# A change to a kernel

A Trainium2 kernel in raw Bass. Each change is traced through the code before it is run; then its result is given, and at the end why.

## The inputs

From the reference program:

~~~python
kernel_name = 'mk_cond_seq_d4_seqx_r8_e497c7'
~~~

The reference program's inputs, by name, type and shape:

~~~text
x: float32 [4, 256, 128]
cond_1024: float32 [4, 128]
mask_BxSxSx11_ik0: int32 [4, 256, 256, 11]
L0_cond_W_mod: float32 [128, 768]
L0_cond_b_mod: float32 [768]
L0_cond_W_qkv: float32 [128, 3072]
L0_cond_W_out: float32 [1024, 128]
L0_cond_b_out: float32 [128]
L0_cond_W1: float32 [128, 512]
L0_cond_b1: float32 [512]
L0_cond_W2: float32 [512, 128]
L0_cond_b2: float32 [128]
L1_cond_W_self: float32 [128, 256]
L1_cond_b_self: float32 [128]
L1_cond_w_bias: float32 [11]
L1_cond_b_bias: float32 []
L1_cond_Wq: float32 [2, 128, 128]
L1_cond_bq: float32 [2, 128]
L1_cond_Wk: float32 [2, 128, 128]
L1_cond_bk: float32 [2, 128]
L1_cond_Wout: float32 [2, 16, 8, 128]
L1_cond_bout: float32 [2, 128]
L2_cond_ln_g: float32 [128]
L2_cond_ln_b: float32 [128]
L2_cond_Wg: float32 [128, 128]
L2_cond_bg: float32 [128]
L2_cond_Wb: float32 [128, 128]
L2_cond_bb: float32 [128]
L2_cond_Wqkv: float32 [384, 128]
L2_cond_bqkv: float32 [384]
L2_cond_Wp: float32 [128, 128]
L2_cond_bp: float32 [128]
L2_cond_W1: float32 [512, 128]
L2_cond_b1: float32 [512]
L2_cond_W2: float32 [128, 512]
L2_cond_b2: float32 [128]
L3_cond_Wqkv: float32 [128, 384]
L3_cond_Wproj: float32 [128, 128]
L3_cond_bproj: float32 [128]
L3_cond_W1: float32 [128, 512]
L3_cond_b1: float32 [512]
L3_cond_W2: float32 [512, 128]
L3_cond_b2: float32 [128]
L3_cond_g1: float32 [128]
L3_cond_be1: float32 [128]
L3_cond_g2: float32 [128]
L3_cond_be2: float32 [128]
L3_cond_Wada: float32 [128, 768]
L3_cond_bada: float32 [768]
~~~

## The kernel

This version passes the check below. Parts that the changes do not touch are left out, as marked.

~~~python
import math
from contextlib import ExitStack
import concourse.bass as bass
from concourse import mybir
ALU = mybir.AluOpType
ACT = mybir.ActivationFunctionType
AX_X = mybir.AxisListType.X
F32 = mybir.dt.float32
BF16 = mybir.dt.bfloat16
I32 = mybir.dt.int32
B, T, D = 4, 256, 128
ROOMS = 2
H_ROOMS = 3
NT = T // 128
H = 16
DH0 = 64
DH = D // H
FF = 512
FC = FF // 128
NG, NL = 20, 11
NEG = -9000000000000000.0
MASKED = -1.0e30
EPS = 1e-5
# ... lines 24 to 27 left out
VEC_COLS = dict(mods=14, b_out0=1, b2_0=1, b1_0=4, b_self=1, bq1=2, bk1=2, bout1=2,
                ln_g=1, ln_b=1, bq2=1, bk2=1, bp=1, bproj=1, b2_3=1, b1_3=4, g1=1, be1=1, g2=1, be2=1, cond=4)
def columns(widths):
    at, out = 0, {}
    for name, n in widths.items():
        out[name] = (at, at + n)
        at += n
    return out, at
# ... lines 36 to 39 left out
VEC_AT, VEC_N = columns(VEC_COLS)
(SC0A, SH0A, G0A, GB0A, SC0B, SH0B, G0B, GB0B, SC2, SH2, G2, GB2,
 SC3A, SH3A, G3A, GB3A, SC3B, SH3B, G3B, GB3B) = range(20)
MODS = 20
GH = 4
GROUPS = H // GH
ST_LAG = GH + 2
PV_LAG = ST_LAG + 2
O_LAG = PV_LAG + 1
STEPS = H + O_LAG + 1
PT_RING = 3
STACK_ROWS = 9 * DH
W_PARTS = 4
SHIFT_ROW = 96
PT_LATE_RING = PT_RING + 4
SUM_RING = 4
PV_GROUP = {0: 2, 2: 4, 3: 4}
EXP_LN_SET = "natural_log_exp_and_others"
GELU_SET = "gelu_and_others"
PARTS = 3
COPIES = PARTS * DH
HEADS_PER_O = {0: 2, 2: 4, 3: 4}
EXP_SCALE = {0: float(DH0) ** -0.5, 2: 1.0, 3: float(DH) ** -0.5}
# ... lines 63 to 68 left out
ATTENTIONS = [(layer, b) for layer in (0, 2, 3) for b in range(B)]
HEAVY = [phase for layer, b in ATTENTIONS for phase in ([("gv", b)] if layer == 0 else []) + [("attention", layer, b)]]
FEEDS = {"0b": ("mlp", 0), "2a": ("qkv", 2), "3a": ("qkv", 3), "3b": ("mlp", 3)}
NEEDS = {"0b": ("project", 0), "2a": ("layer1",), "2b": ("project", 2), "3a": ("norm", "2b"), "3b": ("project", 3)}
def urgency(phase):
    name, *args = phase
    if name == "norm" and args[0] == "0a":
        return 0 if args[1] < ROOMS else 4
    if name in ("project", "norm") and args[0] != "3b":
        return {"project": 1, "2b": 2, "2a": 3, "3a": 3, "0b": 5}[name if name == "project" else args[0]]
    return {"edges": 6, "late mods": 7, "layer1": 5, "norm": 8, "qkv": 9, "mlp": 9}[name]
LIGHT = sorted([("late mods",)] + [(name, b) for name in ("edges", "layer1") for b in range(B)]
# ... lines 81 to 83 left out
FM_TICK = 6
Y_TICK = 2
PROJECT_CHUNKS = {0: [(0, 3), (3, 6), (6, 8)], 2: [(0, 2), (2, 3), (3, 4)], 3: [(0, 2), (2, 3), (3, 4)]}
PROJECT_EARLY = 2
TICKS = {"late mods": 2, "norm": FM_TICK + 2, "edges": 8, "gv": H // 2 + 2 * NT + 1, "attention": 2 * STEPS, "project": len(PROJECT_CHUNKS[0]) + 1,
         "mlp": Y_TICK + 2, "layer1": L1_START + L1_TICKS, "qkv": 5}
STACK_TICKS = 12
EXTRA_EVERY = 4
U_BASE = {a: H * n for n, a in enumerate(ATTENTIONS)}
G_BASE = {a: GROUPS * n for n, a in enumerate(ATTENTIONS)}
O_BASE = {a: sum(H // HEADS_PER_O[x[0]] for x in ATTENTIONS[:n]) for n, a in enumerate(ATTENTIONS)}
FIRST_LATE = B * H
FIRST_LATE_G = B * GROUPS
def pt_slot(u):
    return u % PT_RING if u < FIRST_LATE else (u - FIRST_LATE + PT_RING) % PT_LATE_RING
def pt_before(u):
    return next((v for v in range(u - 1, -1, -1) if pt_slot(v) == pt_slot(u)), None)
SIDE = [("edges", b) for b in range(B)] + [("layer1", b) for b in range(B)]
def mT_step_of(layer, group):
    return GH * (group + 1) - (layer == 0)
SCORE_TICKS = 2 * H - 1
EDGE_TICKS = 24
def schedule():
    order, ticks, ended = [], {}, {}
    step = 0
    def tick(phase):
        order[-1][phase in LIGHT].append(phase)
        ticks[phase] = ticks.get(phase, 0) + 1
        if ticks[phase] == TICKS[phase[0]]:
            ended[phase] = step
    def can_start(phase):
# ... lines 115 to 117 left out
        if name == "attention":
            layer, b = args
            n = ATTENTIONS.index((layer, b))
            if n >= ROOMS and ("project", *ATTENTIONS[n - ROOMS]) not in ended:
                return False
            return ticks.get(("gv", b), 0) >= 2 if layer == 0 else ended.get(("qkv", layer, b), step) + STACK_TICKS <= step
# ... lines 124 to 142 left out
        if name == "qkv":
            n = ATTENTIONS.index(tuple(args))
            if ("late mods",) not in ended or (n > B and ("qkv", *ATTENTIONS[n - 1]) not in ended):
                return False
            if n < B + ROOMS:
                return ticks.get(("attention", *ATTENTIONS[n - ROOMS]), 0) > SCORE_TICKS
            return ("attention", *ATTENTIONS[n - H_ROOMS]) in ended
        return True
    def next_light():
        latest = next(reversed([p for p in ticks if p in LIGHT and p not in SIDE]), None)
        if latest and latest not in ended:
            return latest
        if latest and latest[0] == "norm" and latest[1] in FEEDS:
            return (*FEEDS[latest[1]], latest[2])
        return next((p for p in LIGHT if p not in ended and p not in SIDE and p[0] not in ("qkv", "mlp") and can_start(p)), None)
# ... lines 158 to 176 left out
def walk(phases, light_first=False):
    going = {}
    for heavy, light in SCHEDULE:
        once = list(dict.fromkeys(light))
        for phase in once + heavy + light[len(once):] if light_first else heavy + light:
            if phase not in going:
                name, *args = phase
                going[phase] = phases[name](*args) if name in phases else iter(())
            next(going[phase], None)
def score_heads(layer, i):
    if layer != 0:
        return [i] if i < H else []
    return [i, i + 1] if i < H and i % 2 == 0 else []
def turned_heads(layer, i):
    n = i - ST_LAG
    if layer != 0:
        return [n] if 0 <= n < H else []
    return [n, n + 1] if 0 <= n < H and n % 2 == 0 else []
def mT_step(layer, i):
    return next((g for g in range(GROUPS) if mT_step_of(layer, g) == i), None)
SCHEDULE = schedule()
LIGHT_ORDER = list(dict.fromkeys(phase for _, light in SCHEDULE for phase in light))
NORMS = [p for p in LIGHT_ORDER if p[0] == "norm"]
NORMS_TO_H = [p for p in NORMS if p[1] != "2b"]
ENDED_ORDER = list(dict.fromkeys(phase for _, light in SCHEDULE[::-1] for phase in light[::-1]))[::-1]
X_UPDATES = [p for p in ENDED_ORDER if p[0] in ("project", "mlp", "layer1") or p[:2] == ("norm", "2b")]
QKVS = [p for p in LIGHT_ORDER if p[0] == "qkv"]
MLPS = [p for p in LIGHT_ORDER if p[0] == "mlp"]
def x_before(phase):
    earlier = [p for p in ENDED_ORDER[:ENDED_ORDER.index(phase)] if p in X_UPDATES and p[-1] == phase[-1]]
    return X_UPDATES.index(earlier[-1]) + 1 if earlier else 0
def x_after(*phase):
    return X_UPDATES.index(phase) + 1
def h_after(name, b):
    return NORMS_TO_H.index(("norm", name, b)) + 1
def s_plan():
    plan = []
    def gv(b):
        plan.extend(("W", n) for n in range(W_PARTS if b == 0 else 0))
        for n in range(H // 2):
            plan.append(("G", n, b))
            yield
        for t in range(NT):
            for name in ("V by act", "V by dve"):
                plan.append((name, t, b))
                yield
    def attention(*a):
        for i in range(STEPS):
            plan.extend(("s", U_BASE[a] + h) for h in score_heads(a[0], i))
            g = mT_step(a[0], i)
            if g is not None and a[0] == 0:
                plan.append(("mT", G_BASE[a] + g))
            yield
            if g is not None and a[0] != 0:
                plan.append(("mT", G_BASE[a] + g))
            yield
    walk(dict(gv=gv, attention=attention))
    return plan
S_PLAN = s_plan()
S_BANK_OF = {key: n % 2 for n, key in enumerate(S_PLAN)}
def o_at(layer, i):
    v, n = i - O_LAG, HEADS_PER_O[layer]
    return v // n if 0 <= v < H and v % n == n - 1 else None
def work_plan():
    plan = []
    def norm(name, b):
        plan.append(("tok", name, b))
        for _ in range(FM_TICK):
            yield
        plan.append(("fm", name, b))
        yield
    def late_mods():
        plan.extend([("mods",), ("qw",)])
        yield
    def project(layer, b):
        plan.append(("proj", layer, b))
        yield
    def mlp(layer, b):
        plan.extend(("ff", layer, c, b) for c in range(2))
        for _ in range(Y_TICK):
            yield
        plan.append(("y", layer, b))
        yield
# ... lines 260 to 272 left out
    def qkv(layer, b):
        plan.append(("qk", layer, b))
        for _ in range(3):
            yield
        plan.append(("v", layer, b))
        yield
    walk({"late mods": late_mods} | dict(norm=norm, project=project, mlp=mlp, layer1=layer1, qkv=qkv))
    return plan
SIDE_KEYS = ("nz", "sf", "q1", "kv1", "y1", "s1", "wT", "qw")
WORK = work_plan()
W_BANK_OF = {key: int(key[0] in SIDE_KEYS or (key[0] == "ff" and key[2] == 1)) for key in WORK}
IN_BANK = [[key for key in WORK if W_BANK_OF[key] == n] for n in range(2)]
def cond_seq_kernel(nc, x_t, adj, w0, wqk0, w1, w2, w3, wp2, wproj3, vecs, rows, out_t):
    with ExitStack() as ctx:
        def sb(name, shape, dt=F32):
            return ctx.enter_context(nc.sbuf_tensor(name, shape, dt))
        def sem(name):
            return ctx.enter_context(nc.semaphore(name))
# ... lines 291 to 321 left out
        qk0 = big[:, :, :].rearrange("p r (c s t) -> p r c s t", c=H // 2, s=2)
        stacks = big[:, :, :].bitcast(BF16).rearrange("p r (s h t) -> p r s h t", s=2, h=H)
        room = sb("room", [128, ROOMS, NT * H * DH0])
        wqk0s = room[:, 0, :].rearrange("p (h n) -> p h n", h=H)
        v0 = room[:, :, :].rearrange("p r (t n) -> p r t n", t=NT)
        room3 = sb("room3", [128, ROOMS, H * T // 2])
        qk0b = room3[:, :, :].bitcast(BF16).rearrange("p r (c s t) -> p r c s t", c=H // 2, s=2)
        parts = room3[:, :, 0:3 * T].bitcast(BF16).rearrange("p r (n s t) -> p r n s t", s=2, n=PARTS)
        rest = room3[:, :, 3 * T:5 * T].rearrange("p r (s t) -> p r s t", s=2)
        oT = sb("oT", [128, ROOMS, 8, T])
# ... lines 332 to 365 left out
        psum = ctx.enter_context(nc.psum_tensor("psum", [128, 8, 512], F32))
        S_BANK, ST_BANK, O_BANK, W_BANK = 0, 2, 4, 6
        scratch = nc.dram_tensor("scratch", [ROOMS, 2, PARTS, DH, H * T], BF16).ap()
# ... lines 369 to 386 left out
        def col(at, name, i=0, n=1):
            return vec[:, VEC_AT[name][0] + i:VEC_AT[name][0] + i + n]
        with nc.Block() as block:
            @block.sync
            def _(sp):
                mod0 = slice(*W0_AT["mod"])
                sp.dma_start(vec[:], vecs).then_inc(first_in, 16)
                sp.dma_start(w0s[:, mod0], w0[:, mod0]).then_inc(first_in, 16)
                sp.dma_start(xT[:, 0, :], x_t[0]).then_inc(x_loaded[0], 16)
                for s in range(2):
                    sp.dma_start(wqk0s[s * DH0:(s + 1) * DH0], wqk0[:, s]).then_inc(wqk_in, 16)
                for b in range(1, B):
                    sp.dma_start(xT[:, b, :], x_t[b]).then_inc(x_loaded[b], 16)
                sp.dma_start(w0s[:, mod0.stop:], w0[:, mod0.stop:]).then_inc(w0_in, 16)
                sp.dma_start(wbias[:], rows[0:1, D:D + NL + 1].broadcast_to([128, NL + 1])).then_inc(wbias_in, 16)
                sp.dma_start(w1s[:], w1).then_inc(weights_in, 16)
                sp.dma_start(w2s[:], w2).then_inc(weights_in, 16)
                sp.dma_start(w3s[:], w3).then_inc(weights_in, 16)
                sp.dma_start(bv2[:], rows[0:1, 0:D].broadcast_to([128, D])).then_inc(weights_in, 16)
            @block.gpsimd
            def _(pool):
                done = [0]
                def step(ins):
                    done[0] += 1
                    ins.then_inc(consts_step, 1)
                    pool.wait_ge(consts_step, done[0])
# ... lines 413 to 421 left out
            def _(act):
                act.wait_ge(first_in, 32)
                nc.scalar.activation(silu[:, 0, :], col(0, "cond", 0, B), ACT.Exp, scale=-1.0).then_inc(act_exp_c, 1)
            @block.vector
            def _(dve):
                done = [0]
                def step(ins):
                    done[0] += 1
                    ins.then_inc(setup_step, 1)
                    dve.wait_ge(setup_step, done[0])
# ... lines 432 to 437 left out
                step(nc.vector.tensor_tensor(raw[:, 0:6, :], psum[:, 2, 0:6 * B].rearrange("p (c b) -> p c b", b=B),
                                             col(0, "mods", 0, 6).unsqueeze(2).broadcast_to([128, 6, B]), ALU.add))
                def block_mods(base, sc, sh, gate, bias):
                    nc.vector.tensor_scalar(mods_all[:, base, :], raw[:, sc, :], 1.0, None, ALU.add)
                    nc.vector.tensor_copy(mods_all[:, base + 1, :], raw[:, sh, :])
                    nc.vector.tensor_copy(mods_all[:, base + 2, :], raw[:, gate, :])
                    step(nc.vector.tensor_scalar(mods_all[:, base + 3, :], raw[:, gate, :], bias, None, ALU.mult))
                block_mods(SC0A, 1, 0, 2, col(0, "b_out0"))
                block_mods(SC0B, 4, 3, 5, col(0, "b2_0"))
                nc.vector.tensor_scalar(bq1s[:], col(0, "bq1", 0, 2), float(DH) ** -0.5, None, ALU.mult)
                nc.vector.tensor_tensor(bout1[:], col(0, "bout1", 0), col(0, "bout1", 1), ALU.add)
            @block.tensor
            def _(pe):
                pe.wait_ge(first_in, 32)
                pe.wait_ge(silu_ready, 1)
                for c in range(6):
                    at = W0_AT["mod"][0] + D * c
                    mm = nc.tensor.matmul(psum[:, 2, B * c:B * c + B], w0s[:, at:at + D], silu[:, 0, :],
                                          start=True, stop=True)
                mm.then_inc(mods_full, 1)
        pads_in = sem("pads_in")
        late_step = sem("late_step")
        work_full = [sem(f"work_full{i}") for i in range(2)]
        adj_loaded = [sem(f"adj_loaded{b}") for b in range(B)]
        stats_ready = sem("stats_ready")
        mv_ready = sem("mv_ready")
        lnv_ready = sem("lnv_ready")
        rstd_ready = sem("rstd_ready")
        xn_ready = sem("xn_ready")
        h_ready = sem("h_ready")
        xb_ready = sem("xb_ready")
        x_ready = sem("x_ready")
        ff_ready = sem("ff_ready")
        g_full = sem("g_full")
        v_full = sem("v_full")
        g_ready = sem("g_ready")
        gb_ready = sem("gb_ready")
        v_by_act = sem("v_by_act")
        v_by_dve = sem("v_by_dve")
        vpad_ready = sem("vpad_ready")
        part1_ready = sem("part1_ready")
        rest_ready = sem("rest_ready")
        part2_ready = sem("part2_ready")
        part3_ready = sem("part3_ready")
        part_in_dram = [sem(f"part{p}_in_dram") for p in range(PARTS)]
        stack_zero = sem("stack_zero")
        stack_sel = sem("stack_sel")
        stack_ready = sem("stack_ready")
        s_full = sem("s_full")
        max_done = sem("max_done")
        max_joined = sem("max_joined")
        negm_hi = sem("negm_hi")
        m2_ready = sem("m2_ready")
        mT_full = sem("mT_full")
        mT_ready = sem("mT_ready")
        mT_spread = sem("mT_spread")
        st_full = sem("st_full")
        pt_ready = sem("pt_ready")
        pairsum_ready = sem("pairsum_ready")
        pt_used = sem("pt_used")
        sums_ready = sem("sums_ready")
        lnsum_ready = sem("lnsum_ready")
        rden_ready = sem("rden_ready")
        o_done = sem("o_done")
        adjw_ready = sem("adjw_ready")
        cond_step = sem("cond_step")
        nz_ready = sem("nz_ready")
        sf_ready = sem("sf_ready")
        sfrep_ready = sem("sfrep_ready")
        q1_ready = sem("q1_ready")
        kbd_ready = sem("kbd_ready")
        vbd_ready = sem("vbd_ready")
        aff_masked = sem("aff_masked")
        aff_biased = sem("aff_biased")
        amax_ready = sem("amax_ready")
        aff_shifted = sem("aff_shifted")
        aff_exp = sem("aff_exp")
        asum_ready = sem("asum_ready")
        arec_ready = sem("arec_ready")
        wgt_ready = sem("wgt_ready")
        wT_ready = sem("wT_ready")
        y1_sum = sem("y1_sum")
        out_stored = sem("out_stored")
        def bank(key):
            return psum[:, W_BANK + W_BANK_OF[key], :]
        def wait_full(eng, key):
            eng.wait_ge(work_full[W_BANK_OF[key]], IN_BANK[W_BANK_OF[key]].index(key) + 1)
        read_by = {}
        def wait_free(pe, key):
            keys = IN_BANK[W_BANK_OF[key]]
            if keys.index(key):
                signal, value = read_by[keys[keys.index(key) - 1]]
                pe.wait_ge(signal, value)
        def s_bank(*key):
            return psum[:, S_BANK + S_BANK_OF[key], :]
        def wait_s_bank_free(pe, *key):
            at = S_PLAN.index(key)
            if at >= 2:
                kind, n, *b = S_PLAN[at - 2]
                if kind == "W":
                    pe.wait_ge((w_by_act, w_by_dve)[n % 2], n // 2 + 1)
                    return
                reader, of_batch = {"s": (max_done, 0), "mT": (mT_ready, 0), "G": (g_ready, H // 2),
                                    "V by act": (v_by_act, NT), "V by dve": (v_by_dve, NT)}[kind]
                pe.wait_ge(reader, n + 1 + (of_batch * b[0] if b else 0))
        def w_heads(n):
            return wqk0t[:, :, 4 * DH0 * n:4 * DH0 * (n + 1)].rearrange("p s (h d) -> p s h d", d=DH0)
        def mod(i, b):
            return mods_all[:, i, b:b + 1]
        with nc.Block() as block:
            @block.sync
            def _(sp):
                for b in range(B):
                    if b >= ROOMS:
                        sp.wait_ge(cond_step, 7 * (b - ROOMS) + 4)
                    for n in range(NT):
                        nodes = slice(n * 128, (n + 1) * 128)
                        sp.dma_start(adj_s[:, b % ROOMS, 0, n, :].rearrange("p (m l) -> p m l", l=NL),
                                     adj[b, nodes, 0:NG, :]).then_inc(adj_loaded[b], 16)
                        sp.dma_start(adj_s[:, b % ROOMS, 1, n, :].rearrange("p (m l) -> p m l", l=NL),
                                     adj[b, 0:NG, nodes, :].rearrange("m p l -> p m l")).then_inc(adj_loaded[b], 16)
                sp.wait_ge(pads_zero, 2)
                for src, dst in ((wp2, wpad[2]), (wproj3, wpad[3])):
                    by_j = src.rearrange("(g j d) n -> j d g n", g=4, j=4)
                    for j in range(4):
                        sp.dma_start(dst[32 * j:32 * j + DH, :, :], by_j[j]).then_inc(pads_in, 16)
                for a, (_, layer, b) in enumerate(QKVS):
                    r = b % ROOMS
                    if a >= ROOMS:
                        sp.wait_ge(stack_ready, 16 * 2 * PARTS * (a - ROOMS + 1))
                    for p in range(PARTS):
                        sp.wait_ge((part1_ready, part2_ready, part3_ready)[p], (2, 1, 1)[p] * (a + 1))
                        for s in range(2):
                            sp.dma_start(scratch[r, s, p].rearrange("d (h t) -> h d t", h=H), parts[:, r, p, s]
                                         ).then_inc(part_in_dram[p], 16)
                    if a < ROOMS:
                        sp.wait_ge(stack_zero, 4 * a + 2)
                    else:
                        sp.wait_ge(st_full, U_BASE[ATTENTIONS[B + a - ROOMS]] + H)
                    for p in range(PARTS):
                        sp.wait_ge(part_in_dram[p], 16 * 2 * (a + 1))
                        copies = scratch[r, 0, p].unsqueeze(0).broadcast_to([PARTS, DH, H * T])
                        sp.dma_start(stacks[COPIES * p:COPIES * (p + 1), r, 0].rearrange("c h t -> c (h t)"), copies
                                     ).then_inc(stack_ready, 16)
                    if a < ROOMS:
                        sp.wait_ge(stack_zero, 4 * a + 4)
                    for o in range(PARTS):
                        sp.dma_start(stacks[COPIES * o:COPIES * (o + 1), r, 1].rearrange("c h t -> c (h t)"),
                                     scratch[r, 1].rearrange("p d n -> (p d) n")).then_inc(stack_ready, 16)
                for b in range(B):
                    sp.wait_ge(x_ready, x_after("mlp", 3, b))
                    sp.dma_start(out_t[b], xT[:, b, :]).then_inc(out_stored, 16)
                sp.wait_ge(out_stored, 16 * B)
            @block.gpsimd
            def _(pool):
                zeros = [0]
                latest = {}
                def attention(layer, b):
                    for i in range(STEPS):
                        yield
                        if 0 <= i - ST_LAG < H and layer == 0:
                            u = U_BASE[layer, b] + i - ST_LAG
                            pool.wait_ge(pt_ready, u + 1)
                            if u >= SUM_RING:
                                pool.wait_ge(pt_used, u - SUM_RING + 1)
                            nc.gpsimd.tensor_tensor(pairsum[:, u % SUM_RING, :], pt[:, pt_slot(u), 0:T],
                                                    pt[:, pt_slot(u), T:2 * T], ALU.add
                                                    ).then_inc(pairsum_ready, 1)
                            latest[pairsum_ready] = u + 1
                        g = mT_step(layer, i)
                        if g is not None and layer != 0:
                            at = G_BASE[layer, b] + g
                            for signal, value in latest.items():
                                pool.wait_ge(signal, value)
                            pool.wait_ge(mT_ready, at + 1)
                            nc.gpsimd.tensor_copy(stacks[SHIFT_ROW:128, b % ROOMS, 0, GH * g:GH * (g + 1), :],
                                                  mT[SHIFT_ROW:128, at % 2, :].unsqueeze(1).broadcast_to(
                                                      [128 - SHIFT_ROW, GH, T])).then_inc(mT_spread, 1)
                            pool.wait_ge(mT_spread, at - FIRST_LATE_G + 1)
                        half = {ST_LAG + H // 2: 0, ST_LAG + H: 1}.get(i)
                        if layer == 0 and b >= B - ROOMS and half is not None:
                            for signal, value in latest.items():
                                pool.wait_ge(signal, value)
                            pool.wait_ge(st_full, U_BASE[layer, b] + (half + 1) * H // 2)
                            for n in range(2):
                                at = (2 * half + n) * H * T // 4
                                nc.gpsimd.memset(big[64:128, b % ROOMS, at:at + H * T // 4], 0.0
                                                 ).then_inc(stack_zero, 1)
                            zeros[0] += 2
                            pool.wait_ge(stack_zero, zeros[0])
                            if half == 1:
                                by_half = sel[SHIFT_ROW:128].unsqueeze(2).broadcast_to([128 - SHIFT_ROW, GH, NT, 128])
                                for g in range(GROUPS):
                                    keys = stacks[SHIFT_ROW:128, b % ROOMS, 1, GH * g:GH * (g + 1), :]
                                    nc.gpsimd.tensor_copy(keys.rearrange("p h (n t) -> p h n t", n=NT), by_half
                                                          ).then_inc(stack_sel, 1)
# ... lines 634 to 636 left out
                def layer1(b):
# ... lines 638 to 640 left out
                    for tick in range(L1_TICKS):
                        i = tick - L1_MASK
                        if 0 <= i < L1_UNITS:
# ... lines 644 to 646 left out
                            t, d = i // 2, i % 2
                            bias = bias1[:, b, d, t * NG:(t + 1) * NG].unsqueeze(1).broadcast_to([128, H, NG])
                            nc.gpsimd.tensor_tensor(aff[:, i], aff[:, i], bias, ALU.add).then_inc(aff_biased, 1)
                            latest[aff_biased] = first + i + 1
                        w = tick - L1_MAX
                        if 0 <= w < L1_UNITS:
                            pool.wait_ge(amax_ready, first + w + 1)
                            pool.wait_ge(aff_biased, first + w + 1)
                            nc.gpsimd.tensor_tensor(aff[:, w], aff[:, w],
                                                    amax[:, w, :].unsqueeze(2).broadcast_to([128, H, NG]),
                                                    ALU.subtract).then_inc(aff_shifted, 1)
                            latest[aff_shifted] = first + w + 1
                        if tick in L1_WEIGHTS:
# ... lines 660 to 663 left out
                            nc.gpsimd.tensor_tensor(wgt[:, w % 2, :, 0:NG], aff[:, w],
                                                    arec[:, w, :].unsqueeze(2).broadcast_to([128, H, NG]),
                                                    ALU.mult).then_inc(wgt_ready, 1)
                            latest[wgt_ready] = first + w + 1
                        yield
                def norm(name, b):
                    for _ in range(3):
                        yield
                    gb = {"0a": GB0A, "0b": GB0B, "2a": GB2, "2b": SH2, "3a": GB3A, "3b": GB3B}[name]
                    updates = x_before(("norm", name, b))
                    if updates:
                        pool.wait_ge(x_ready, updates)
                    else:
                        pool.wait_ge(x_loaded[b], 16)
                    nc.gpsimd.tensor_scalar(xb[:, b], xT[:, b], mod(gb, b), None, ALU.add).then_inc(xb_ready, 1)
                    latest[xb_ready] = NORMS.index(("norm", name, b)) + 1
                def qkv(layer, b):
                    a = QKVS.index(("qkv", layer, b))
                    for _ in range(4):
                        yield
                    pool.wait_ge(rest_ready, 2 * (a + 1))
                    pool.wait_ge(part2_ready, a + 1)
                    if a >= ROOMS:
                        pool.wait_ge(part_in_dram[2], 16 * 2 * (a - ROOMS + 1))
                    nc.gpsimd.tensor_tensor(parts[:, b % ROOMS, 2], rest[:, b % ROOMS], parts[:, b % ROOMS, 1],
                                            ALU.subtract).then_inc(part3_ready, 1)
                    latest[part3_ready] = a + 1
                done = [0]
                def step(ins):
                    done[0] += 1
                    ins.then_inc(more_step, 1)
                    pool.wait_ge(more_step, done[0])
# ... lines 696 to 706 left out
                step(nc.gpsimd.affine_select(out=mask1[:], in_=mask1[:], compare_op=ALU.is_ge, fill=0.0, base=0,
                                             pattern=[[-DH, H], [0, NG]], channel_multiplier=1))
                step(nc.gpsimd.affine_select(out=mask1[:], in_=mask1[:], compare_op=ALU.is_ge, fill=0.0, base=DH - 1,
                                             pattern=[[DH, H], [0, NG]], channel_multiplier=-1))
                by_head = mask2[:, :].rearrange("p (h g) -> p h g", g=DH)
                step(nc.gpsimd.memset(mask2[:], 1.0))
                step(nc.gpsimd.affine_select(out=by_head, in_=by_head, compare_op=ALU.is_ge, fill=0.0, base=0,
                                             pattern=[[-32, 4], [0, DH]], channel_multiplier=1))
                step(nc.gpsimd.affine_select(out=by_head, in_=by_head, compare_op=ALU.is_ge, fill=0.0, base=31,
                                             pattern=[[32, 4], [0, DH]], channel_multiplier=-1))
                nc.gpsimd.memset(m2[:], 0.0)
                nc.gpsimd.memset(vpad[:], 1.0)
# ... lines 719 to 724 left out
            def _(act):
# ... lines 726 to 745 left out
                def gv(b):
# ... lines 747 to 754 left out
                    for t in range(NT):
                        if b >= ROOMS:
                            act.wait_ge(pt_used, U_BASE[0, b - ROOMS] + H)
                        act.wait_ge(v_full, 2 * (NT * b + t) + 1)
                        nc.scalar.copy(v0[:, b % ROOMS, t, 0:512], s_bank("V by act", t, b)).then_inc(v_by_act, 1)
                        yield
                        yield
                def attention(layer, b):
                    width = NT * T if layer != 3 else T + 128
                    for i in range(STEPS):
# ... lines 765 to 776 left out
                        if 0 <= i - ST_LAG < H:
                            u = U_BASE[layer, b] + i - ST_LAG
                            act.wait_ge(st_full, u + 1)
                            if pt_before(u) is not None:
                                act.wait_ge(pt_used, pt_before(u) + 1)
# ... lines 782 to 786 left out
                        if o is not None:
                            o += O_BASE[layer, b]
                            if layer == 0:
                                act.wait_ge(pt_used, U_BASE[layer, b] + i - O_LAG + 1)
                                if o >= 2:
                                    act.wait_ge(o_done, o - 1)
# ... lines 793 to 801 left out
                def mlp(layer, b):
                    yield
                    nc.scalar.preload_act_table_set(GELU_SET)
                    for c in range(FC):
                        key = ("ff", layer, c // 2, b)
                        wait_full(act, key)
                        done = FC * MLPS.index(("mlp", layer, b)) + c + 1
                        nc.scalar.activation(ff[:, c, :], bank(key)[:, (c % 2) * T:(c % 2 + 1) * T], ACT.Gelu,
                                             bias=col(0, "b1_0" if layer == 0 else "b1_3", c)
                                             ).then_inc(ff_ready, 1)
                        read_by[key] = (ff_ready, done)
                    nc.scalar.preload_act_table_set(EXP_LN_SET)
                def layer1(b):
# ... lines 815 to 824 left out
                    for d in range(2):
                        nc.scalar.activation(q1T[:, d], bank(("q1", b))[:, d * T:(d + 1) * T], ACT.Identity,
                                             bias=bq1s[:, d:d + 1], scale=float(DH) ** -0.5
                                             ).then_inc(q1_ready, 1)
                    read_by["q1", b] = (q1_ready, 2 * (b + 1))
# ... lines 830 to 845 left out
                def qkv(layer, b):
                    a = QKVS.index(("qkv", layer, b))
                    yield
                    if a < ROOMS:
                        act.wait_ge(s_full, U_BASE[ATTENTIONS[B + a - ROOMS]] + H)
                    else:
                        for p in range(PARTS):
                            act.wait_ge(part_in_dram[p], 16 * 2 * (a - ROOMS + 1))
                    key = ("qk", layer, b)
                    wait_full(act, key)
# ... lines 856 to 866 left out
            def _(dve):
                xb_at = [0] * B
                def gated(key, b, gate, x_updates):
                    wait_full(dve, key)
                    dve.wait_ge(xb_ready, xb_at[b])
                    nc.vector.scalar_tensor_tensor(out=xT[:, b], in0=bank(key)[:, 0:T], scalar=mod(gate, b),
                                                   in1=xb[:, b], op0=ALU.mult, op1=ALU.add
                                                   ).then_inc(x_ready, 1)
                    read_by[key] = (x_ready, x_updates)
# ... lines 876 to 907 left out
                def gv(b):
# ... lines 909 to 912 left out
                    for n in range(H // 2):
                        if b >= ROOMS and n == 0:
                            dve.wait_ge(st_full, U_BASE[0, b - ROOMS] + H)
                        dve.wait_ge(g_full, H // 2 * b + n + 1)
                        nc.vector.tensor_copy(qk0[:, b % ROOMS, n], s_bank("G", n, b).rearrange(
                            "p (s t) -> p s t", s=2)).then_inc(g_ready, 1)
                        yield
                    for t in range(NT):
                        yield
                        if b >= ROOMS:
                            dve.wait_ge(pt_used, U_BASE[0, b - ROOMS] + H)
                        dve.wait_ge(v_full, 2 * (NT * b + t) + 2)
                        nc.vector.tensor_copy(v0[:, b % ROOMS, t, 512:1024], s_bank("V by dve", t, b)).then_inc(v_by_dve, 1)
                        yield
                def attention(layer, b):
                    for i in range(STEPS):
                        for h in score_heads(layer, i):
                            u = U_BASE[layer, b] + h
                            at = G_BASE[layer, b] + h // GH
                            g, j = at % 2, h % GH
# ... lines 933 to 941 left out
                            if j == GH - 1:
# ... lines 943 to 952 left out
                                if layer == 0:
                                    halves = m2[:, g].rearrange("p q (r c) -> p q r c", r=2)
                                    hi, lo = halves[:, :, :, 0:GH], halves[:, :, :, GH:2 * GH]
                                    neg = negm[:, g, 0:NT].unsqueeze(2).broadcast_to([128, NT, 2, GH])
                                else:
                                    hi = m2[:, g, :, SHIFT_ROW:SHIFT_ROW + GH]
# ... lines 959 to 964 left out
                        if o is not None and layer != 0:
                            o += O_BASE[layer, b]
                            dve.wait_ge(pt_used, U_BASE[layer, b] + i - O_LAG + 1)
                            nc.vector.stream_shuffle(rden[:, o % 2, :], psum[:, O_BANK + o % 2, 0:T], [DH] * 32
                                                     ).then_inc(sums_ready, 1)
                        yield
# ... lines 971 to 978 left out
                def project(layer, b):
                    for _ in PROJECT_CHUNKS[layer]:
                        yield
                    gated(("proj", layer, b), b, {0: G0A, 2: G2, 3: G3A}[layer], x_after("project", layer, b))
                def mlp(layer, b):
                    for _ in range(Y_TICK + 1):
                        yield
                    gated(("y", layer, b), b, {0: G0B, 3: G3B}[layer], x_after("mlp", layer, b))
                def late_mods():
                    yield
                    done = [0]
                    def step(ins):
                        done[0] += 1
                        ins.then_inc(late_step, 1)
                        dve.wait_ge(late_step, done[0])
                    wait_full(dve, ("mods",))
                    step(nc.vector.tensor_tensor(raw[:, 6:14, :], bank(("mods",))[:, 0:8 * B].rearrange(
                        "p (c b) -> p c b", b=B), col(0, "mods", 6, 8).unsqueeze(2).broadcast_to([128, 8, B]), ALU.add))
                    read_by["mods",] = (late_step, 1)
                    def mod4(i):
                        return mods_all[:, i, :]
# ... lines 1000 to 1016 left out
                def edges(b):
                    adj_m = [adj_s[:, b % ROOMS, d].rearrange("p i (m l) -> p (i m) l", l=NL) for d in range(2)]
                    wb = wbias[:, 0:NL].unsqueeze(1).broadcast_to([128, NT * NG, NL])
                    dve.wait_ge(wbias_in, 16)
                    dve.wait_ge(adj_loaded[b], 16 * 2 * NT)
# ... lines 1022 to 1044 left out
                def layer1(b):
# ... lines 1046 to 1055 left out
                    nc.vector.tensor_copy(sfrep[:, :, 0:NG],
                                          sfT[:, 0:NG].unsqueeze(1).broadcast_to([128, 4, NG])
                                          ).then_inc(sfrep_ready, 1)
                    nc.vector.tensor_scalar(sfb[:], sfT[:], bout1[:, 0:1], None, ALU.add
# ... lines 1060 to 1064 left out
                    for d in range(2):
                        src = bank(("kv1", b))[:, d * NG:(d + 1) * NG].unsqueeze(1)
                        nc.vector.scalar_tensor_tensor(out=kbd[:, d].rearrange("p (h m) -> p h m", h=H),
                                                       in0=src.broadcast_to([128, H, NG]), scalar=col(0, "bk1", d),
                                                       in1=mask1[:], op0=ALU.add, op1=ALU.mult
                                                       ).then_inc(kbd_ready, 1)
                    for d in range(2):
                        src = bank(("kv1", b))[:, T + d * D:T + (d + 1) * D]
                        nc.vector.tensor_tensor(vbd[:, d], src.rearrange("p (c n) -> p c n", c=4),
                                                mask2[:].unsqueeze(1).broadcast_to([128, 4, 32]), ALU.mult
                                                ).then_inc(vbd_ready, 1)
                    read_by["kv1", b] = (vbd_ready, 2 * (b + 1))
                    yield
                    for tick in range(L1_TICKS):
# ... lines 1079 to 1088 left out
                        if 0 <= i < L1_UNITS:
                            t, d = i // 2, i % 2
                            wait_full(dve, ("s1", i, b))
                            keep = keep1[:, b, d, t * NG:(t + 1) * NG].unsqueeze(1).broadcast_to([128, H, NG])
                            nc.vector.tensor_tensor(aff[:, i], bank(("s1", i, b))[:, 0:H * NG].rearrange(
                                "p (h m) -> p h m", h=H), keep, ALU.mult).then_inc(aff_masked, 1)
# ... lines 1095 to 1110 left out
                def qkv(layer, b):
# ... lines 1112 to 1128 left out
                    if a >= H_ROOMS:
                        dve.wait_ge(pt_used, U_BASE[ATTENTIONS[B + a - H_ROOMS]] + H)
                    for t in range(NT):
                        src = bank(v)[:, t * D:(t + 1) * D].rearrange("p (h d) -> p h d", h=H)
                        if layer == 2:
                            ins = nc.vector.tensor_tensor(vpad[:, vroom, t, :, 0:DH], src,
                                                          bv2[:, :].rearrange("p (h d) -> p h d", h=H), ALU.add)
                        else:
                            ins = nc.vector.tensor_copy(vpad[:, vroom, t, :, 0:DH], src)
                        ins.then_inc(vpad_ready, 1)
                    read_by[v] = (vpad_ready, NT * (a + 1))
# ... lines 1140 to 1142 left out
            def _(pe):
                def done(ins, key):
                    ins.then_inc(work_full[W_BANK_OF[key]], 1)
# ... lines 1146 to 1194 left out
                def attention(layer, b):
                    hpo = HEADS_PER_O[layer]
                    if layer != 0:
                        a = QKVS.index(("qkv", layer, b))
                        vroom = a % H_ROOMS
                    g_base, u_base, o_base = G_BASE[layer, b], U_BASE[layer, b], O_BASE[layer, b]
                    def scores(h):
                        u = u_base + h
                        bk = s_bank("s", u)
                        wait_s_bank_free(pe, "s", u)
                        keys, qs = stacks[0:STACK_ROWS, b % ROOMS, 1, h], stacks[0:STACK_ROWS, b % ROOMS, 0, h]
                        for q in range(NT):
                            lhs = qs[:, q * 128:(q + 1) * 128]
# ... lines 1208 to 1216 left out
                    def score_pair(pair):
                        pe.wait_ge(gb_ready, H // 2 * b + pair[0] // 2 + 1)
                        for h in pair:
                            wait_s_bank_free(pe, "s", u_base + h)
                        for q in range(NT):
                            for h in pair:
                                half = slice(DH0 * (h % 2), DH0 * (h % 2 + 1))
                                ins = nc.tensor.matmul(s_bank("s", u_base + h)[:, q * T:(q + 1) * T],
                                                       qk0b[half, b % ROOMS, h // 2, 0, q * 128:(q + 1) * 128],
                                                       qk0b[half, b % ROOMS, h // 2, 1, :], start=True, stop=True)
                                if q == NT - 1:
                                    ins.then_inc(s_full, 1)
                    def shift_rows(g):
                        wait_s_bank_free(pe, "mT", g_base + g)
                        pe.wait_ge(m2_ready, g_base + g + 1)
                        dst = s_bank("mT", g_base + g)[:, 0:T // 2].bitcast(BF16)
                        for q in range(NT):
                            ins = nc.tensor.transpose(dst[:, q * 128:(q + 1) * 128], m2[:, (g_base + g) % 2, q, :],
                                                      identb[:])
                        ins.then_inc(mT_full, 1)
                    def scores_t(h):
# ... lines 1238 to 1243 left out
                        for k in range(NT):
                            lhs, rhs = stacks[:, b % ROOMS, 1, h, k * 128:(k + 1) * 128], stacks[:, b % ROOMS, 0, h]
                            q0 = k * 128 if layer == 3 else 0
                            at = k * T
                            dst = bk[:, at:at + T - q0]
                            ins = nc.tensor.matmul(dst, lhs, rhs[:, q0:T], start=True, stop=(layer == 2))
                            if layer == 3:
                                ins = nc.tensor.matmul(bk[:, at:at + 128], identb[:], mask_kq[:], start=False, stop=True)
                        ins.then_inc(st_full, 1)
                    def turned_pair(pair):
                        u = u_base + pair[0]
# ... lines 1255 to 1262 left out
                        for k in range(NT):
                            for h in pair:
                                half = slice(DH0 * (h % 2), DH0 * (h % 2 + 1))
                                nc.tensor.matmul(psum[:, ST_BANK + h % 2, k * T:(k + 1) * T],
                                                 qk0[half, b % ROOMS, h // 2, 1, k * 128:(k + 1) * 128],
                                                 qk0[half, b % ROOMS, h // 2, 0, :], start=True, stop=False)
                            for h in pair:
                                half = slice(DH0 * (h % 2), DH0 * (h % 2 + 1))
                                ins = nc.tensor.matmul(psum[:, ST_BANK + h % 2, k * T:(k + 1) * T],
                                                       sel[half, h % GH, :], mT[half, g % 2, :], start=False, stop=True)
                                if k == NT - 1:
                                    ins.then_inc(st_full, 1)
                    def values(heads):
                        m = 128 // hpo
                        q0 = 128 if layer == 3 else 0
                        if heads[0] == 0 and layer == 0:
                            pe.wait_ge(v_by_act, NT * (b + 1))
                            pe.wait_ge(v_by_dve, NT * (b + 1))
                        if heads[0] == 0 and layer != 0:
                            pe.wait_ge(vpad_ready, NT * (a + 1))
                        o = o_base + heads[0] // hpo
                        bk = psum[:, O_BANK + o % 2, :]
                        if heads[0] % hpo == 0 and o >= 2:
                            pe.wait_ge(o_done, o - 1)
                        pe.wait_ge(pt_ready, u_base + heads[-1] + 1)
                        for k in range(NT):
                            for h in heads:
                                at = m * (h % hpo)
                                lhs = v0[:, b % ROOMS, k, h * DH0:(h + 1) * DH0] if layer == 0 else vpad[:, vroom, k, h, :]
                                qk = k * q0
                                ins = nc.tensor.matmul(bk[at:at + m, qk:T], lhs,
                                                 pt[:, pt_slot(u_base + h), k * T:(k + 1) * T - qk],
                                                 start=(k == 0), stop=(k == NT - 1))
                                if k == NT - 1 and layer != 0:
                                    ins.then_inc(pt_used, 1)
                        if layer != 0:
                            return
                        pe.wait_ge(pairsum_ready, u_base + heads[-1] + 1)
                        for h in heads:
                            at = m * (h % hpo)
                            u = u_base + h
                            nc.tensor.matmul(bk[at:at + m, T:2 * T], ones[:, 0:m],
                                             pairsum[:, u % SUM_RING, :], start=True, stop=True
                                             ).then_inc(pt_used, 1)
                    if layer != 0:
                        pe.wait_ge(stack_ready, 16 * 2 * PARTS * (a + 1))
                        pe.wait_ge(stack_sel, GROUPS * min(a + 1, ROOMS))
                    for i in range(STEPS):
                        heads = score_heads(layer, i)
                        if len(heads) == 2:
                            score_pair(heads)
                        elif heads:
                            scores(i)
                        g = mT_step(layer, i)
                        if g is not None and layer == 0:
                            shift_rows(g)
                        yield
                        if g is not None and layer != 0:
                            shift_rows(g)
                        heads = turned_heads(layer, i)
                        if len(heads) == 2:
                            turned_pair(heads)
                        elif heads:
                            scores_t(i - ST_LAG)
                        n = PV_GROUP[layer]
                        if 0 <= i - PV_LAG < H and (i - PV_LAG) % n == n - 1:
                            values(range(i - PV_LAG - n + 1, i - PV_LAG + 1))
                        yield
                def late_mods():
                    cond = col(0, "cond", 0, B)
                    pe.wait_ge(weights_in, 16 * 4)
                    chunks = [(w3s, W3_AT["ada"][0] + D * c, silu[:, 0, :]) for c in range(6)]
                    chunks += [(w2s, W2_AT["gamma"][0], cond), (w2s, W2_AT["beta"][0], cond)]
                    key = ("mods",)
                    wait_free(pe, key)
                    for n, (w, at, c) in enumerate(chunks):
                        ins = nc.tensor.matmul(bank(key)[:, B * n:B * n + B], w[:, at:at + D], c, start=True, stop=True)
                    done(ins, key)
                    key = ("qw",)
                    wait_free(pe, key)
                    for b in range(B):
                        ins = nc.tensor.matmul(bank(key)[0:1, D * b:D * b + D], cond[:, b:b + 1],
                                               w1s[:, W1_AT["self_q"][0]:W1_AT["self_q"][1]], start=True, stop=True)
                    done(ins, key)
                    yield
                def project(layer, b):
                    chunks = H // HEADS_PER_O[layer]
                    key = ("proj", layer, b)
                    wait_free(pe, key)
                    if layer != 0:
                        pe.wait_ge(pads_in, 16 * 8)
# ... lines 1354 to 1386 left out
                    def w1(name, d=0):
                        at = W1_AT[name][0] + d * D
                        return w1s[:, at:at + D]
# ... lines 1390 to 1477 left out
def kernel(**inputs):
# ... lines 1479 to 1482 left out
    def pack(*blocks):
        return np.ascontiguousarray(np.concatenate(blocks, axis=1))
    def heads_out(w):
        c = w.shape[0] // 128
        return w.reshape(c, 128, w.shape[1]).transpose(1, 0, 2).reshape(128, c * w.shape[1])
    def vcols(*vectors):
        return [v.reshape(-1, 128).T for v in vectors]
# ... lines 1490 to 1518 left out
    for name, v in arrays.items():
        arrays[name] = v = np.ascontiguousarray(v)
        args[name] = nc.dram_tensor(name, v.shape, mybir.dt.from_np(v.dtype), kind="ExternalInput").ap()
    out_t = nc.dram_tensor("out_t", (B, D, T), F32, kind="ExternalOutput").ap()
# ... lines 1523 to 1526 left out
~~~

## The check

Each version is built for the chip and then run in the instruction-level simulator with its race detector on. The run must end, and the outputs must be finite and agree with the reference within bounds. A version can fail by a data race, a semaphore race, a deadlock, NaN or inf, wrong values, a read of memory that it has not written, or a refusal by the build. The simulator fills memory that was never written with NaN and refuses most reads of bytes that still belong to an earlier tile. The race detector takes semaphore waits and drains, with what follows from them, as order. Queue order serves between TensorE's matmuls and transposes, except in the row-tile case below; on another engine it does not order a compute instruction's write after an earlier compute instruction's read, whatever the distance. It also counts as data races, when nothing orders them, two engines on one PSUM bank and 32-partition quadrant, reads included; two matmuls from different row tiles of one tiling mode into one bank and quadrant; and two Pool instructions in which different Q7 cores both read or both write the same 16 partitions, the cores being counted from each operand's start partition. A wait on an engine's compute instruction covers its earlier compute instructions. Most reads of SBUF or PSUM bytes last written under another tensor's name are refused, padding included.

## Change 1, to the kernel above

~~~diff
--- before.py
+++ after.py
@@ -482,7 +482,7 @@
         part_in_dram = [sem(f"part{p}_in_dram") for p in range(PARTS)]
         stack_zero = sem("stack_zero")
         stack_sel = sem("stack_sel")
-        stack_ready = sem("stack_ready")
+        stack_ready = [sem(f"stack_ready{half}") for half in range(2)]
         s_full = sem("s_full")
         max_done = sem("max_done")
         max_joined = sem("max_joined")
@@ -564,26 +564,30 @@
                 for a, (_, layer, b) in enumerate(QKVS):
                     r = b % ROOMS
                     if a >= ROOMS:
-                        sp.wait_ge(stack_ready, 16 * 2 * PARTS * (a - ROOMS + 1))
+                        for half in range(2):
+                            sp.wait_ge(stack_ready[half], 16 * 2 * PARTS * (a - ROOMS + 1))
                     for p in range(PARTS):
                         sp.wait_ge((part1_ready, part2_ready, part3_ready)[p], (2, 1, 1)[p] * (a + 1))
                         for s in range(2):
                             sp.dma_start(scratch[r, s, p].rearrange("d (h t) -> h d t", h=H), parts[:, r, p, s]
                                          ).then_inc(part_in_dram[p], 16)
-                    if a < ROOMS:
-                        sp.wait_ge(stack_zero, 4 * a + 2)
-                    else:
-                        sp.wait_ge(st_full, U_BASE[ATTENTIONS[B + a - ROOMS]] + H)
-                    for p in range(PARTS):
-                        sp.wait_ge(part_in_dram[p], 16 * 2 * (a + 1))
-                        copies = scratch[r, 0, p].unsqueeze(0).broadcast_to([PARTS, DH, H * T])
-                        sp.dma_start(stacks[COPIES * p:COPIES * (p + 1), r, 0].rearrange("c h t -> c (h t)"), copies
-                                     ).then_inc(stack_ready, 16)
-                    if a < ROOMS:
-                        sp.wait_ge(stack_zero, 4 * a + 4)
-                    for o in range(PARTS):
-                        sp.dma_start(stacks[COPIES * o:COPIES * (o + 1), r, 1].rearrange("c h t -> c (h t)"),
-                                     scratch[r, 1].rearrange("p d n -> (p d) n")).then_inc(stack_ready, 16)
+                    for half in range(2):
+                        heads, at = slice(half * H // 2, (half + 1) * H // 2), half * H * T // 2
+                        if a < ROOMS:
+                            sp.wait_ge(stack_zero, 4 * a + 2)
+                        else:
+                            sp.wait_ge(st_full, U_BASE[ATTENTIONS[B + a - ROOMS]] + (half + 1) * H // 2)
+                        for p in range(PARTS):
+                            sp.wait_ge(part_in_dram[p], 16 * 2 * (a + 1))
+                            copies = scratch[r, 0, p, :, at:at + H * T // 2].unsqueeze(0).broadcast_to([PARTS, DH, H * T // 2])
+                            sp.dma_start(stacks[COPIES * p:COPIES * (p + 1), r, 0, heads].rearrange("c h t -> c (h t)"), copies
+                                         ).then_inc(stack_ready[half], 16)
+                        if a < ROOMS:
+                            sp.wait_ge(stack_zero, 4 * a + 4)
+                        for o in range(PARTS):
+                            sp.dma_start(stacks[COPIES * o:COPIES * (o + 1), r, 1, heads].rearrange("c h t -> c (h t)"),
+                                         scratch[r, 1, :, :, at:at + H * T // 2].rearrange("p d n -> (p d) n")
+                                         ).then_inc(stack_ready[half], 16)
                 for b in range(B):
                     sp.wait_ge(x_ready, x_after("mlp", 3, b))
                     sp.dma_start(out_t[b], xT[:, b, :]).then_inc(out_stored, 16)
@@ -1305,9 +1309,11 @@
                                              pairsum[:, u % SUM_RING, :], start=True, stop=True
                                              ).then_inc(pt_used, 1)
                     if layer != 0:
-                        pe.wait_ge(stack_ready, 16 * 2 * PARTS * (a + 1))
+                        pe.wait_ge(stack_ready[0], 16 * 2 * PARTS * (a + 1))
                         pe.wait_ge(stack_sel, GROUPS * min(a + 1, ROOMS))
                     for i in range(STEPS):
+                        if i == H // 2 and layer != 0:
+                            pe.wait_ge(stack_ready[1], 16 * 2 * PARTS * (a + 1))
                         heads = score_heads(layer, i)
                         if len(heads) == 2:
                             score_pair(heads)
~~~

### Trace

1. The diff, hunk by hunk.
   - Hunk 1: `stack_ready` becomes two semaphores, `stack_ready0` and `stack_ready1`.
   - Hunk 2a: the SP wait at `a >= ROOMS` is made on both.
   - Hunk 2b: the six stack DMAs per `a` become twelve, in two head halves. Each half is released by `stack_zero` or by `st_full` at `(half + 1) * H // 2`. Buffers: `stacks` rows 0 to 71 and `scratch`.
   - Hunk 3: PE waits `stack_ready[0]` at the start of `attention` and `stack_ready[1]` at `i == H // 2`.

2. Counts. `DH` = 128/16 = 8, `COPIES` = 24, `STACK_ROWS` = 72. Each half issues 3 DMAs to side 0 and 3 to side 1, so each semaphore gains 6 × 16 = 96 per `a`, which is `16 * 2 * PARTS`. For `a` = 0, 1 and 7 the PE targets are 96, 192 and 768, all exact. The SP target at `a` = 2 is 96, and at `a` = 7 it is 576. No count is short.

3. Shapes. With half = 0, `heads` is 0:8 and `at` is 0; with half = 1, 8:16 and 2048. The destination `[24, 8, 256]` merges to `[24, 2048]`. The side 0 source is `[3, 8, 2048]` by broadcast, the same nesting that the old line used with 4096. For side 1, "p d n -> (p d) n" still merges because p steps 8 rows of d. Partitions come from dim 0 alone, and queue SP is legal for DRAM to SBUF. One more semaphore is a small growth.

4. Does the first pass over the rooms write before zeroing? `big` per room is 4096 fp32. The Pool half 0 memsets cover fp32 0 to 2047, which is stack side 0; half 1 covers side 1. Side 0 of either head half waits `4 * a + 2`, side 1 waits `4 * a + 4`. These also follow `st_full` for the `qk0` heads 0 to 7 and 8 to 15 that alias those bytes. The zero and alias order is kept.

5. Does the earlier release at `a >= 2` overwrite live stacks? Heads 0 to 7 are rewritten once `st_full` is at U_BASE + 8. `scores_t(h)` runs `ST_LAG` = 6 steps after `scores(h)`, and the Trainium skill says matmuls start and complete in program order, so both readers of heads 0 to 7 are done. Half 1 waits for +16. Pool's spread writes rows 96 to 127, which the DMAs do not touch. The bytes themselves are safe from the previous attention.

6. Does `scratch` get rewritten early? The two SP waits reach 96 × (a − 1), which covers both halves of `a − 2`, the last user of that room. This rests on those waits meaning what they count, which is the next question.

7. Can `stack_ready[n] >= 96 * (a + 1)` be met by increments of `a + 1`? SP issues the DMAs of `a`, then those of `a + 1`, without waiting for the former's `stack_ready`; its own wait reaches only two uses back. The Trainium skill's DMA page says completion is not FIFO per issuing engine, and that two DMAs in flight on one semaphore can fill each other's count. So PE's wait for `a` must come before the increments of `a + 1` can begin.

8. What gave that order before? For `a + 1 >= 2`, the DMAs began after `st_full` = U_BASE of attention `a − 1`, plus 16. The last `scores_t` of that attention is at i = 6 + 15 = 21. If the next attention starts on PE when scores end at i = 16 (`SCORE_TICKS` = 31 points to this spacing), its `pe.wait_ge(stack_ready, ...)` stood earlier in PE's stream than that `st_full`. The increments of `a + 1` were therefore after the wait. The exact heavy spacing is in a left-out part of `schedule`.

9. After the change, half 0. Take `a` = 1 and `a + 1` = 2. The half 0 DMAs of 2 wait for `st_full` = U_BASE[2,0] + 8, reached at i = 6 + 7 = 13, tick about 27. PE's wait `stack_ready[0] >= 192` for `a` = 1 stands at the start of attention (2,1), about step 16 of (2,0). The release now precedes the wait. The other gate is data: qkv(2,2) may start once attention index 4 + 2 − 3 = 3, that is (0,3), has ended, about step 10 of (2,0) under the same spacing. It does not need attention (2,1) to have begun. The 96 increments of `a` = 2 can then arrive with those of `a` = 1 not yet waited for.

10. After the change, half 1. PE's `stack_ready[1]` wait moved to i = 8 of attention `a`. The half 1 DMAs of `a + 1` wait for +16 of attention `a − 1`, at its i = 21, when attention `a` is at about i = 5. Again the release precedes the wait, by three steps.
    The first pair is also exposed: qkv(2,1) starts once (0,3) passes 31 ticks, about when (2,0) starts, and `stack_zero` 8 follows `st_full` of (0,3). Neither depends on (2,0) reaching i = 8, where `stack_ready[1] >= 96` stands.

11. Could another wait order it? `part_in_dram` is raised by the `scratch` writes only. SP's `stack_ready[half]` wait at `a` = 2 needs 96, one use behind. `stack_sel` and `stack_zero` come from Pool after layer 0. ACT's `qkv` waits on `s_full` and `part_in_dram`. No printed line orders the increments of `a + 1` after the full count of `a`. Separate `adj_loaded[b]`, `x_loaded[b]` and `part_in_dram[p]` semaphores match this requirement.

12. Consequence. A count that a mixture can meet makes the wait itself ambiguous. No cycle appears: half 0 needs only the earlier attention's eight heads, and attention `a` reaches i = 8 needing its own half 1, which needs +16 of attention `a − 2`.

13. Forecast. Bytes, shapes, counts and zeroing hold. The weak place is the pair of counters shared by consecutive `a`: the earlier half release and the later half 1 wait take away the PE order that kept one use's increments behind the previous use's wait. A semaphore race is the likeliest result. The doubt is the hidden tick spacing in `schedule` and the left-out part of `qkv`.

Verdict before the run: it fails with a semaphore race (chance of passing: 25 in 100).

### Result

The version failed with a semaphore race.

~~~text
SemaphoreRace: SP (I-216) increments semaphore 155:stack_ready1 from 96 to 112 and is not ordered after PE (I-5806)'s wait for it >= 96, which can be met by SP (I-185) (incremented it to 16), SP (I-187) (incremented it to 32), SP (I-189) (incremented it to 48), SP (I-191) (incremented it to 64), SP (I-192) (incremented it to 80), SP (I-193) (incremented it to 96) and also by SP (I-187) (incremented it to 32), SP (I-189) (incremented it to 48), SP (I-191) (incremented it to 64), SP (I-192) (incremented it to 80), SP (I-193) (incremented it to 96) and this update: on hardware the wait may pass after either.
~~~

## Trying a fix

Step 10 found it: SP I-216 begins the half 1 increments of `a` = 1 on `stack_ready1`, 96 to 112, unordered against PE I-5806's `>= 96` at `i == H // 2`. Each half needs one semaphore per room, at SP's reuse wait too.

~~~diff
--- before.py
+++ after.py
@@ -483,5 +483,5 @@
         stack_zero = sem("stack_zero")
         stack_sel = sem("stack_sel")
-        stack_ready = [sem(f"stack_ready{half}") for half in range(2)]
+        stack_ready = [[sem(f"stack_ready{half}_{r}") for r in range(ROOMS)] for half in range(2)]
         s_full = sem("s_full")
         max_done = sem("max_done")
@@ -566,5 +566,5 @@
                     if a >= ROOMS:
                         for half in range(2):
-                            sp.wait_ge(stack_ready[half], 16 * 2 * PARTS * (a - ROOMS + 1))
+                            sp.wait_ge(stack_ready[half][a % ROOMS], 16 * 2 * PARTS * (a // ROOMS))
                     for p in range(PARTS):
                         sp.wait_ge((part1_ready, part2_ready, part3_ready)[p], (2, 1, 1)[p] * (a + 1))
@@ -582,5 +582,5 @@
                             copies = scratch[r, 0, p, :, at:at + H * T // 2].unsqueeze(0).broadcast_to([PARTS, DH, H * T // 2])
                             sp.dma_start(stacks[COPIES * p:COPIES * (p + 1), r, 0, heads].rearrange("c h t -> c (h t)"), copies
-                                         ).then_inc(stack_ready[half], 16)
+                                         ).then_inc(stack_ready[half][a % ROOMS], 16)
                         if a < ROOMS:
                             sp.wait_ge(stack_zero, 4 * a + 4)
@@ -588,5 +588,5 @@
                             sp.dma_start(stacks[COPIES * o:COPIES * (o + 1), r, 1, heads].rearrange("c h t -> c (h t)"),
                                          scratch[r, 1, :, :, at:at + H * T // 2].rearrange("p d n -> (p d) n")
-                                         ).then_inc(stack_ready[half], 16)
+                                         ).then_inc(stack_ready[half][a % ROOMS], 16)
                 for b in range(B):
                     sp.wait_ge(x_ready, x_after("mlp", 3, b))
@@ -1310,9 +1310,9 @@
                                              ).then_inc(pt_used, 1)
                     if layer != 0:
-                        pe.wait_ge(stack_ready[0], 16 * 2 * PARTS * (a + 1))
+                        pe.wait_ge(stack_ready[0][a % ROOMS], 16 * 2 * PARTS * (a // ROOMS + 1))
                         pe.wait_ge(stack_sel, GROUPS * min(a + 1, ROOMS))
                     for i in range(STEPS):
                         if i == H // 2 and layer != 0:
-                            pe.wait_ge(stack_ready[1], 16 * 2 * PARTS * (a + 1))
+                            pe.wait_ge(stack_ready[1][a % ROOMS], 16 * 2 * PARTS * (a // ROOMS + 1))
                         heads = score_heads(layer, i)
                         if len(heads) == 2:
~~~

Uses `a` and `a + 1` now count on different semaphores. Use `a + 2` increments only after SP has waited for the full 96 of use `a` in each half, so its increments follow the counted ones. PE's targets become 96 for `a` = 0 and 1, and 384 for 6 and 7; SP's at `a` = 2 is 96. Two more semaphores should fit. The remaining risk is a data race exposed by the earlier stack writes, or a left-out use of `stack_ready`; both look unlikely. Chance of passing: 88 in 100.

The patched version passed the check.

The run confirms that per-room counters in each half close the race, with half 0's earlier release and PE's later half 1 wait kept (half 1 is released no earlier than before the change); the patched version was not run on a chip. It cures the fault, adds no wait and gives up two more semaphores. The half 0 split was not tested alone, so its need is not proven. PE's half 1 wait could instead return to the start of `attention`; that was not run, and it would leave half 0's earlier release on a counter that consecutive uses share.

## Why change 1 failed

The deciding rule, from the Trainium skill's DMA page, is that two DMAs in flight on one semaphore can fill each other's count. Before the change PE waited at the start of `attention`, likely ahead of the PE work that the next use's DMAs need; the spacing is left out. For the reported pair the releases by `stack_zero` come no earlier than before; what differs is that PE's half 1 wait moved to `i == H // 2`.

The trace in hindsight. The forecast was right. Step 10's first pair, `a` = 0 and 1 in half 1, is the reported one, and step 7 supplied the rule. The deciding part of step 11 holds: SP's wait at `a` = 2 needs only the 96 of one use and stands behind use 1's DMAs in SP's stream, so it cannot order them.

Step 9's half 0 case, `a` = 1 against 2, leans on the left-out spacing in `schedule`, as do the tick positions in steps 8 and 10. The message does not name half 0, and no run tested that half alone. The patched version gives it separate semaphores per room as well.

Step 11's "after layer 0" is wrong as written: Pool raises `stack_zero` and `stack_sel` inside layer 0's `attention`, for `b >= B - ROOMS`. Its conclusion does not depend on that. Its example of `part_in_dram[p]` does not fit either: all uses share that semaphore, and SP's DMAs stay in order on it because SP waits for its full count before it issues those of the next use.

To carry over. When a wait on a DMA group moves later, or the next group's release moves earlier, check that the next use's increments on the same semaphore are still ordered after that wait, or after the increments that it counts; otherwise restore such an order or give each use in flight its own semaphore.
